# A change to a kernel

A Trainium2 kernel in raw Bass. Each change is traced through the code before it is run; then its result is given, and at the end why.

## The inputs

From the reference program:

~~~python
kernel_name = 'mk_perceiver_d1_seqx_r2_a6c956'
~~~

The reference program's inputs, by name, type and shape:

~~~text
x: float32 [8, 64, 512]
ctx_1024: float32 [8, 1601, 512]
L0_xattn_Wq: float32 [512, 512]
L0_xattn_bq: float32 [512]
L0_xattn_Wk: float32 [512, 512]
L0_xattn_bk: float32 [512]
L0_xattn_Wv: float32 [512, 512]
L0_xattn_bv: float32 [512]
L0_xattn_ln_gamma: float32 [512]
L0_xattn_ln_beta: float32 [512]
L0_attn_q_weight: float32 [512, 16, 32]
L0_attn_v_weight: float32 [512, 16, 32]
L0_attn_out_w: float32 [512, 512]
L0_attn_out_b: float32 [512]
L0_ffn_w_q: float32 [512, 512]
L0_ffn_w_k: float32 [512, 512]
L0_ffn_w_gate: float32 [512, 64]
L0_ffn_value_experts: float32 [8, 8, 512, 64]
L0_ffn_output_experts: float32 [8, 8, 64, 512]
~~~

## The kernel

This version passes the check below. Parts that the changes do not touch are left out, as marked.

~~~python
from contextlib import ExitStack
from math import sqrt
import concourse.bass as bass
from concourse import mybir
F32 = mybir.dt.float32
F32R = mybir.dt.float32r
BF16 = mybir.dt.bfloat16
ALU = mybir.AluOpType
ACT = mybir.ActivationFunctionType
AX_X = mybir.AxisListType.X
P = 128
MASKED = -1e30
LN_EPS = 1e-5
def perceiver_block(nc, a, out):
    B, S, D = a["x"].shape
    T = a["ctx_1024"].shape[1]
    N = B * S
    KC = D // P
    NT = N // P
    ROWS = 4
    CH = T // (P * ROWS)
    REM = T - CH * P * ROWS
    NSLOT = CH * ROWS + 1
# ... lines 24 to 27 left out
    NE = 8
# ... lines 29 to 34 left out
    with ExitStack() as ctx:
        def sb(name, shape, dt=F32):
            return ctx.enter_context(nc.sbuf_tensor(name, shape, dt))
        def sem(name):
            return ctx.enter_context(nc.semaphore(name))
        raw = sb("raw", [P, NSLOT, D])
        hi = sb("hi", [P, NSLOT, D], F32R)
        lo = sb("lo", [P, NSLOT, D], F32R)
# ... lines 43 to 45 left out
        g32 = sb("g32", [P, KC, D])
        mb = sb("mb", [P, KC, D])
        wk = sb("wk", [P, KC, D])
        kv = sb("kv", [P, B, D])
# ... lines 50 to 52 left out
        gh = sb("gh", [P, KC, D], F32R)
        gl = sb("gl", [P, KC, D], F32R)
# ... lines 55 to 64 left out
        cb = sb("cb", [P, KC, P])
# ... lines 66 to 81 left out
        cross = par
        g32f, ghf, glf = (t[:, :, :].rearrange("p k n -> p (k n)") for t in (g32, gh, gl))
        left, right, srow = raw[0:64, 12, :], raw[0:64, 11, :], raw[:, 10, :]
        wv_again = raw[:, 4:8, :]
        wv_raw = sx[:, 4:8, :]
        z = sx[:, 0:4, :]
        tmp = raw[:, 9:11, :]
        wg_raw = raw[:, 8, :].rearrange("p (k n) -> p k n", n=P)
        wg_hi = hi[:, 8, :].rearrange("p (k n) -> p k n", n=P)
        wg_lo = lo[:, 8, :].rearrange("p (k n) -> p k n", n=P)
# ... lines 92 to 96 left out
        gate_rep = [wk, g32]
# ... lines 98 to 101 left out
        gsc = raw[:, 11, :].rearrange("p (r n) -> p r n", r=2)
# ... lines 103 to 106 left out
        gmax = sb("gmax", [P, NT * H2])
        acc = ctx.enter_context(nc.psum_tensor("acc", [P, 3, 512], F32))
        mir = ctx.enter_context(nc.psum_tensor("mir", [P, 3, 512], F32))
        bank = [acc[:, n, :] for n in range(3)] + [mir[:, n, :] for n in range(3)] + [
# ... lines 111 to 116 stand in the diff
        c_mm, c_done, ld_bq = sem("c_mm"), sem("c_done"), sem("ld_bq")
        s_stats, s_aggr, s_var, s_rstd, s_norm = (
            [sem(f"{s}{n}") for n in range(4)] for s in ("s_stats", "s_aggr", "s_var", "s_rstd", "s_norm"))
        xT_mm, xT_hi, xT_lo = sem("xT_mm"), sem("xT_hi"), sem("xT_lo")
        w_hi, w_lo = sem("w_hi"), sem("w_lo")
        q_mm, q_done = sem("q_mm"), sem("q_done")
        ctx_hi, ctx_lo, ctx_sum, sum_out = (sem(s) for s in ("ctx_hi", "ctx_lo", "ctx_sum", "sum_out"))
        gram_mm, cr_act, cr_dve, g_up, mir_mm, g_add, gt_mm, gh_done, gl_done = (
            sem(s) for s in ("gram_mm", "cr_act", "cr_dve", "g_up", "mir_mm", "g_add", "gt_mm", "gh_done", "gl_done"))
        m_mm, m_done, kv_mm, kv_done = (sem(s) for s in ("m_mm", "m_done", "kv_mm", "kv_done"))
        half_ones, s_mm, srow_done, sT_mm, s_done, r_mm, pick_done = (
            sem(s) for s in ("half_ones", "s_mm", "srow_done", "sT_mm", "s_done", "r_mm", "pick_done"))
        bk_near, rk_near, rv_sum, right_near, rb_done, r2_mm, r2_done = (
            sem(s) for s in ("bk_near", "rk_near", "rv_sum", "right_near", "rb_done", "r2_mm", "r2_done"))
        att_mm, y_done, xb_done, z_done, x1_done, ob_done = (
            sem(s) for s in ("att_mm", "y_done", "xb_done", "z_done", "x1_done", "ob_done"))
        qq_done, qq_hi, qq_lo, vv_mm, vv_done, ones_done = (sem(s) for s in ("qq_done", "qq_hi", "qq_lo", "vv_mm", "vv_done", "ones_done"))
        d_mm, d_exp, d_kept, sqb_mm, sqb_done, nv_mm, sv_mm, num_out, sv_rz, rep_mm, sv_done = (
            sem(s) for s in ("d_mm", "d_exp", "d_kept", "sqb_mm", "sqb_done", "nv_mm", "sv_mm", "num_out", "sv_rz", "rep_mm", "sv_done"))
        lg_mm, mx_done, nm_done, e_done, eT_mm, eT_done = (
            sem(s) for s in ("lg_mm", "mx_done", "nm_done", "e_done", "eT_mm", "eT_done"))
        pT_mm, pT_hi, pT_lo, op_mm, x2_done = (sem(s) for s in ("pT_mm", "pT_hi", "pT_lo", "op_mm", "x2_done"))
        k_done, wg_hi_done, wg_lo_done, gl_mm, gT_done, gl2_mm, ge_done, g_step, gm_done = (
            sem(s) for s in ("k_done", "wg_hi_done", "wg_lo_done", "gl_mm", "gT_done", "gl2_mm", "ge_done", "g_step", "gm_done"))
        gmT_mm, gmT_done, gm_stored = (sem(s) for s in ("gmT_mm", "gmT_done", "gm_stored"))
        ld_rep = [sem("ld_rep0"), sem("ld_rep1")]
        ones64_done = sem("ones64_done")
        v_zero, v_mm, v_gated, v_added = (sem(s) for s in ("v_zero", "v_mm", "v_gated", "v_added"))
        den_mm, rden_done, rr_done, num_mm, oT_done = (sem(s) for s in ("den_mm", "rden_done", "rr_done", "num_mm", "oT_done"))
        o_mul, o_hi, o_lo, out_mm, fin, st_out = (sem(s) for s in ("o_mul", "o_hi", "o_lo", "out_mm", "fin", "st_out"))
# ... lines 147 to 165 left out
        def lower(t):
            return t[:, P:16 * P].rearrange("p (m n) -> p m n", m=3)[:, :, 2 * P:4 * P]
# ... lines 168 to 175 left out
        def head_block(t, c, j):
            return t[D1 * j:D1 * j + D1, D1 * c:D1 * c + D1]
        def by_head_of(t):
            return t.rearrange("p (c j d) -> p c j d", j=4, d=D1)
        def spread_heads(t):
            return t[:, 0:P].rearrange("p (c d) -> p c d", d=D1).unsqueeze(2).broadcast_to([P, KC, 4, D1])
        near_heads = headmask[:, :].rearrange("p (j d) -> p j d", d=D1).unsqueeze(1).broadcast_to([P, KC, 4, D1])
        def right_of(b):
            return raw[0:64, 4 + b, :] if b < B - 1 else psum_tmp[0:64, :]
# ... lines 185 to 193 left out
        def near_of(h):
            return kv[:, h % 12, :] if h % 12 < 8 else sx[:, h % 12 - 4, :]
# ... lines 196 to 199 left out
        def three(pe, dst, wh, wl, xh, xl, first, last):
            pe.matmul(dst, wh, xh, start=first, stop=False)
# ... lines 202 to 204 left out
        def _(sp):
            def load_ctx(b, c):
                r, k = chunk(c)
                if c < CH:
                    src = a["ctx_1024"][b, c * P * ROWS:(c + 1) * P * ROWS, :].rearrange("(p r) d -> p r d", r=ROWS)
# ... lines 210 to 216 stand in the diff
            load_ctx(0, 3)
            sp.dma_start(mb[:, :, :], blocks(a["WqT"])).then_inc(ld_wq, 16)
            sp.dma_start(bq[:, :], a["bq"].rearrange("(k p) -> p k", p=P), allow_slow_non_contiguous=True).then_inc(ld_bq, 16)
            sp.dma_start(kv[:, 0:4, :], blocks(a["qw"])).then_inc(ld_qv, 16)
            sp.dma_start(kv[:, 4:8, :], blocks(a["vw"])).then_inc(ld_qv, 16)
            def next_ctx(b, c):
                sp.wait_ge(ctx_sum, b * NADD + (SUMMED[c] - NADD))
                load_ctx(b, c)
            next_ctx(1, 0)
            sp.dma_start(wv_raw, blocks(a["WvT"])).then_inc(ld_wv, 16)
            next_ctx(1, 1)
            sp.dma_start(wk[:, :, :], blocks(a["WkT"])).then_inc(ld_wk, 16)
            next_ctx(1, 2)
            next_ctx(1, 3)
            with sp.Fori(2, B) as b:
                for c in range(CH + 1):
                    next_ctx(b, c)
            sp.wait_ge(ctx_lo, 4 * B)
            sp.wait_ge(ctx_sum, NADD * B)
            sp.dma_start(wv_again, blocks(a["WvT"])).then_inc(ld_wv2, 16)
            sp.dma_start(left[0:32, :], a["bk"].rearrange("(o d) -> o d", o=1).broadcast_to([32, D])).then_inc(ld_bk, 16)
            sp.dma_start(right, a["bv"].rearrange("(o d) -> o d", o=1).broadcast_to([64, D])).then_inc(ld_bv, 16)
            sp.dma_start(raw[:, half(0), :], blocks(a["qw"])).then_inc(ld_w[0], 16)
            sp.wait_ge(mir_mm, B)
            sp.wait_ge(g_add, 5 * B)
            for t, name in ((gamma, "gamma"), (beta, "beta"), (out_b, "out_b")):
                sp.dma_start(t, a[name].rearrange("(o d) -> o d", o=1).broadcast_to([P, D])).then_inc(ld_par, 16)
            sp.wait_ge(kv_mm, B)
            sp.dma_start(raw[:, half(1), :], blocks(a["owT"])).then_inc(ld_w[1], 16)
            sp.wait_ge(wg_hi_done, 1)
            sp.dma_start(wg_raw[:, :, 0:H2 * NE], blocks(a["wg"])).then_inc(ld_wg, 16)
            sp.wait_ge(w_lo, 3)
            sp.dma_start(raw[:, half(0), :], blocks(a["wq2"])).then_inc(ld_w[0], 16)
            sp.wait_ge(w_lo, 4)
            sp.dma_start(raw[:, half(1), :], blocks(a["wk2"])).then_inc(ld_w[1], 16)
            def load_expert(name, e, before):
                sp.wait_ge(w_lo, before)
                sp.dma_start(raw[:, half(e % 2), :], blocks(a[name][e])).then_inc(ld_w[e % 2], 16)
# ... lines 255 to 269 left out
            for e in range(NE):
                load_expert("oe", e, 5 + NE + e)
                if e >= 2:
                    if e == 2:
                        sp.wait_ge(rr_done, 1)
                    else:
                        sp.wait_ge(o_mul, parts(e - 2))
                    load_gates(e)
            outv = out.rearrange("b s d -> (b s) d").rearrange("(i p) d -> p i d", p=P)
            for i in range(NT):
                sp.wait_ge(fin, i + 1)
                sp.dma_start(outv[:, i, :], xres[:, i, :]).then_inc(st_out, 16)
            sp.wait_ge(st_out, 16 * NT)
        @block.gpsimd
        def _(pool):
            pool.memset(ident[:, :], 0.0).then_inc(consts, 1)
            pool.memset(identb[:, :], 0.0).then_inc(consts, 1)
            pool.memset(headmask[:, :], 1.0).then_inc(consts, 1)
            pool.memset(samepos[:, :], 0.0).then_inc(consts, 1)
            pool.memset(causal[:, :], 0.0).then_inc(consts, 1)
            pool.memset(ones[:, :], 1.0).then_inc(consts, 1)
# ... lines 291 to 298 left out
            pool.memset(expo[:, :], -0.5).then_inc(consts, 1)
            pool.memset(neghalf[:, :].bitcast(F32), -0.5).then_inc(consts, 1)
            tie4 = tie[:, :].rearrange("p (g e) -> p g e", e=NE)
            for e in range(NE):
                pool.memset(tie4[:, :, e], float(NE - e)).then_inc(consts, 1)
            pool.wait_ge(consts, 8 + NE)
            for m in (ident, identb):
                pool.affine_select(out=m[:, :], in_=m[:, :], compare_op=ALU.not_equal, fill=1.0, base=0,
                                   pattern=[[-1, P]], channel_multiplier=1).then_inc(consts, 1)
            hm = headmask[:, :].rearrange("p (h d) -> p h d", d=D1)
            pool.affine_select(out=hm, in_=hm, compare_op=ALU.is_ge, fill=0.0, base=0,
                               pattern=[[-D1, 4], [0, D1]], channel_multiplier=1).then_inc(consts, 1)
            pool.wait_ge(consts, 11 + NE)
            pool.affine_select(out=hm, in_=hm, compare_op=ALU.is_ge, fill=0.0, base=D1 - 1,
                               pattern=[[D1, 4], [0, D1]], channel_multiplier=-1).then_inc(consts, 1)
            def rstd_of(n, i):
                pool.wait_ge(s_var[n], i + 1)
                pool.tensor_tensor(rstd[:, i:i + 1], vareps[:, i:i + 1], expo[:, 0:1], ALU.pow).then_inc(s_rstd[n], 1)
            def sums(b, first):
# ... lines 318 to 324 stand in the diff
                    elif not first:
# ... lines 326 to 332 stand in the diff
                                       ALU.add).then_inc(ctx_sum, 1)
                    n += 1
            def masks():
# ... lines 336 to 354 left out
            with pool.Fori(1, B) as b:
# ... lines 356 to 384 left out
                    v = vals[:, i, :, :]
                    pool.tensor_tensor(v, v, tmp[:, i % 2, :].rearrange("p (h k) -> p h k", k=D2), ALU.add).then_inc(v_added, 1)
            with pool.Fori(0, NE) as e:
# ... lines 388 to 395 stand in the diff
                r, k = chunk(c)
                act.wait_ge(ld_ctx[c], b * 16 + 16)
# ... lines 398 to 425 stand in the diff
                               ACT.Copy).then_inc(gh_done, 1)
                act.activation(upper(ghf, 5 * P), upper(g32f, 5 * P), ACT.Copy).then_inc(gh_done, 1)
                act.activation(last_block(ghf), last_block(g32f), ACT.Copy).then_inc(gh_done, 1)
            def m_copy(b, ms=range(KC)):
# ... lines 430 to 456 stand in the diff
            m_copy(B - 2, (0,))
            act.wait_ge(sT_mm, 1)
            act.activation(scol[:, :, :].rearrange("p k (b r) -> p k b r", r=4),
                           bank[7][:, :].rearrange("p (k b r) -> p k b r", k=KC, b=B)[:, :, :, 0:4], ACT.Copy).then_inc(s_done, 1)
            m_copy(B - 2, (1,))
            w_high(W_Q1, 0, 1)
            m_copy(B - 2, (2,))
            def right_part(b):
                act.wait_ge(right_near, 1)
                act.activation(right_of(b), right, ACT.Copy, scale=batch_of[:, b:b + 1]).then_inc(rb_done, 1)
# ... lines 467 to 473 stand in the diff
            def xT_pair_high(n, h):
                for k in range(KC):
                    act.wait_ge(xT_mm, KC + KC * h + k + 1)
                    act.activation(gh[:, k, pair(h)], bank[xT_bank(n, k)][:, pair(h)], ACT.Copy).then_inc(xT_hi, 1)
# ... lines 478 to 482 left out
            for k in range(KC):
                act.wait_ge(q_mm, KC + k + 1)
                act.activation(regroup(qT[:, k, :]), q1_bank(k)[:, :].rearrange("p (t g q) -> p t g q", g=NG, q=16),
                               ACT.Copy).then_inc(q_done, 1)
# ... lines 487 to 489 left out
                act.activation(wvh[:, k, :], xn[:, k, :], ACT.Copy).then_inc(qq_hi, 1)
            act.wait_ge(sqb_mm, 1)
            act.activation(sqb[:, :, :], bank[3][:, 0:NG * H1].rearrange("p (g h) -> p g h", h=H1), ACT.Copy,
                           scale=-INV1).then_inc(sqb_done, 1)
            act.wait_ge(sqb_done, 1)
            def nearness(h):
# ... lines 496 to 498 left out
                for g in range(NG):
                    cols = slice(g * P, (g + 1) * P)
                    act.activation(near_of(h)[:, cols], bank[h % 6][:, cols], ACT.Exp,
                                   bias=sqb[:, g, h:h + 1], scale=2.0 * INV1).then_inc(d_exp, 1)
            def near_high(c):
                act.wait_ge(sv_done, c + 1)
                act.activation(wvh[:, c, :], mb[:, c, :], ACT.Copy).then_inc(pT_hi, 1)
            def near_out(c):
# ... lines 507 to 509 left out
                act.activation(xn[:, c % 2, :], num[:, :], ACT.Copy).then_inc(num_out, 1)
# ... lines 511 to 539 left out
            act.activation(gateT[0:H2 * NE, :], bank[0][0:H2 * NE, :], ACT.Copy).then_inc(gT_done, 1)
            for k in range(KC):
                act.wait_ge(q_mm, 2 * KC + k + 1)
                act.activation(qT[:, k, :], bank[4 + k][:, :], ACT.Copy, scale=SCALE2).then_inc(q_done, 1)
# ... lines 544 to 547 left out
            act.wait_ge(q_mm, 4 * KC)
            w_high(W_VE + 1, 1, 3)
            def expert_high(w, used):
                act.wait_ge(ld_w[w % 2], 16 * (3 + w // 2))
                act.wait_ge(used[0], used[1])
                act.activation(hi[:, half(w % 2), :], raw[:, half(w % 2), :], ACT.Copy).then_inc(w_hi, 1)
            for e in range(NE):
# ... lines 555 to 559 left out
                if e == 0:
                    act.wait_ge(gmT_mm, 1)
                    act.activation(gmT, bank[2][0:H2 * NE, :], ACT.Copy).then_inc(gmT_done, 1)
            def o_high(e, i):
                act.wait_ge(o_mul, NT * e + i + 1)
                act.activation((wvh, gh)[e][:, :, of_tile(i)], o_buf[e][:, :, of_tile(i)], ACT.Copy).then_inc(o_hi, 1)
# ... lines 566 to 572 left out
            for e in range(2, NE):
                expert_high(NE + e, (out_mm, e - 1))
                act.wait_ge(o_mul, parts(e))
                act.activation((wvh, gh)[e % 2][:, :, :], o_buf[e % 2][:, :, :], ACT.Copy).then_inc(o_hi, 1)
        @block.tensor
# ... lines 578 to 589 stand in the diff
                    pe.wait_ge(s_norm[(None, 2, 3)[n]], i + 1)
                    for k in range(KC):
                        mm = pe.transpose(bank[k][:, i * P:(i + 1) * P], xn[:, i, k * P:(k + 1) * P], ident[:, :])
                        if i == NT - 1:
                            mm.then_inc(xT_mm, 1)
            def first_transposes(part):
                if part == 0:
                    pe.wait_ge(consts, 12 + NE)
                else:
                    pe.wait_ge(xT_lo, 2)
                for k in (2 * part, 2 * part + 1):
                    for i in range(NT):
                        pe.wait_ge(s_norm[0], i + 1)
                        mm = pe.transpose(bank[xT_bank(0, k)][:, i * P:(i + 1) * P], xn[:, i, k * P:(k + 1) * P], ident[:, :])
                    mm.then_inc(xT_mm, 1)
# ... lines 605 to 615 stand in the diff
                    mm.then_inc(q_mm, 1)
            def project(wh, wl, banks, n):
                for c in range(KC):
                    for k in range(KC):
                        if c == 0:
                            pe.wait_ge(xT_lo, KC * (n + n // 2) + k + 1)
                        cols = slice(c * P, (c + 1) * P)
                        mm = three(pe, bank[banks + c][:, :], wh[:, k, cols], wl[:, k, cols],
# ... lines 624 to 638 stand in the diff
                        w = hi[0:kk, t, block[0]]
                        pe.matmul(acc[:, 0, 0:3 * P], w, hb[:, 0:3, :], start=start, stop=False, skip_group_check=True)
                        pe.matmul(acc[:, 0, P:3 * P], w, lb[:, 1:3, :], start=False, stop=stop, skip_group_check=True)
                        pe.matmul(mir[:, 2, 0:2 * P], w, lb[:, 0:4:3, :], start=start, stop=stop, skip_group_check=True)
                        w = hi[0:kk, t, block[1]]
                        pe.matmul(acc[:, 1, 0:3 * P], w, hb[:, 1:4, :], start=start, stop=False, skip_group_check=True)
                        pe.matmul(acc[:, 1, P:3 * P], w, lb[:, 2:4, :], start=False, stop=stop, skip_group_check=True)
# ... lines 646 to 652 stand in the diff
                        pe.matmul(acc[:, 2, 2 * P:4 * P], w, hb[:, 0:4:3, :], start=False, stop=stop, skip_group_check=True)
                        mm = pe.matmul(mir[:, 1, :], w, lb, start=start, stop=stop, skip_group_check=True)
                    mm.then_inc(gram_mm, 1)
            def mirror(b):
                pe.wait_ge(cr_act, b * 2 + 2)
                pe.wait_ge(cr_dve, b + 1)
                c2, c3 = cross[:, 0, :], cross[:, 1, :]
                blk = lambda row, n: row[:, n * P:(n + 1) * P]
                c01 = cross[:, 2, :]
                for m, row in enumerate(((blk(c01, 0), blk(c01, 2), blk(c2, 0)),
                                         (blk(c01, 3), blk(c2, 1), blk(c3, 1)),
                                         (blk(c2, 2), blk(c3, 2), blk(c01, 1), blk(c3, 3)))):
                    for n, src in enumerate(row):
                        mm = pe.transpose(mir[:, m, n * P:(n + 1) * P], src, ident[:, :])
                mm.then_inc(mir_mm, 1)
            def g_transposes(b):
                pe.wait_ge(g_add, b * 5 + 5)
                for n, (row, col) in enumerate(((3, 0), (0, 1), (0, 2), (1, 2), (1, 3), (2, 3))):
                    mm = pe.transpose(mir[:, n // 4, (n % 4) * P:(n % 4 + 1) * P], g32[:, row, col * P:(col + 1) * P], ident[:, :])
                mm.then_inc(gt_mm, 1)
            def m_part(b, m, first):
                if first and m == 0:
                    pe.wait_ge(w_lo, 2)
                    pe.wait_ge(q_done, KC)
# ... lines 677 to 684 stand in the diff
                    pe.wait_ge(m_done, b * 4 + m - 1)
                for k in range(KC):
                    rows = slice(m * P, (m + 1) * P)
                    mm = three(pe, bank[6 + m % 2][:, :], gh[:, k, rows], gl[:, k, rows], wvh[:, k, :], wvl[:, k, :],
                               k == 0, k == KC - 1)
                mm.then_inc(m_mm, 1)
            def kv_part(b):
                pe.wait_ge(m_done, b * 4 + 4)
                last = isinstance(b, int) and b == B - 1
                if last:
                    pe.wait_ge(rb_done, B)
                for c in range(KC):
                    for k in range(KC):
                        for j in range(4):
                            cols = slice(c * P + D1 * j, c * P + D1 * j + D1)
                            mm = pe.matmul(head_block(bank[6], c, j), wk[:, k, cols], mb[:, k, cols],
                                           start=(k == 0 and not (last and c)), stop=(k == KC - 1 and not last), skip_group_check=last)
                if last:
                    for c in range(KC):
                        for j in range(4):
                            cols = slice(c * P + D1 * j, c * P + D1 * j + D1)
                            mm = pe.matmul(head_block(bank[6], c, j), left[:, cols], right_of(b)[:, cols],
                                           start=False, stop=True, skip_group_check=True)
                mm.then_inc(kv_mm, 1)
            def kv_of(b, first, halfway, between):
                m_part(b, 0, first)
                m_part(b, 1, first)
                halfway()
                m_part(b, 2, first)
                m_part(b, 3, first)
# ... lines 715 to 725 stand in the diff
                gram(b, False)
                kv_of(b - 1, False, lambda: mirror(b), lambda: g_transposes(b))
            gram(B - 1, False)
            def row_sums():
# ... lines 730 to 742 left out
            def sum_rows():
                pe.wait_ge(g_up, 2 * B)
# ... lines 745 to 750 left out
            def rank2(b):
# ... lines 752 to 757 left out
                for c in range(KC):
                    cols = slice(c * P, (c + 1) * P)
                    mm = pe.matmul(bank[1 + b % 2][:, cols], left[:, cols], right_of(b)[:, cols], start=True, stop=True)
                mm.then_inc(r2_mm, 1)
            def attend(i):
                if i == 0:
                    pe.wait_ge(mir_mm, B)
                    pe.wait_ge(g_add, 5 * B)
# ... lines 766 to 773 left out
                for c in range(KC):
                    for b in (2 * i, 2 * i + 1):
                        cols = slice(c * P, (c + 1) * P)
# ... lines 777 to 807 left out
            def project_1(n):
                for c in range(KC):
                    if n == 0:
                        pe.wait_ge(y_done, (3, 2, 0, 4)[c])
                    for k in range(KC):
                        if c == 0:
                            pe.wait_ge(xT_lo, KC + KC * n + k + 1)
                        cols = slice(c * P, (c + 1) * P)
# ... lines 816 to 951 left out
            def queries_keys(w, c, b):
                for k in range(KC):
                    cols = slice(c * P, (c + 1) * P)
# ... lines 955 to 1031 left out
            def output_products(e):
                pe.wait_ge(w_lo, e + (7 + NE))
                bh, bl = ((wvh, wvl), (gh, gl))[e % 2]
                for i in range(NT):
# ... lines 1036 to 1041 left out
                    elif i == 0:
                        pe.wait_ge(o_lo, parts(e))
                    for k in range(KC):
                        rows = slice(i * P, (i + 1) * P)
                        mm = three(pe, bank[4 + i][:, :], bh[:, k, rows], bl[:, k, rows], hi[:, 4 * (e % 2) + k, :],
                                   lo[:, 4 * (e % 2) + k, :], e == 0 and k == 0, e == NE - 1 and k == KC - 1)
# ... lines 1048 to 1054 left out
        def _(dve):
# ... lines 1056 to 1060 left out
                dve.wait_ge(s_aggr[n], i + 1)
                dve.tensor_scalar(vareps[:, i:i + 1], mv[:, i, 1:2], LN_EPS, None, ALU.add).then_inc(s_var[n], 1)
            def norm_back(n, i):
                src = xn if n == 1 else xres
# ... lines 1065 to 1072 stand in the diff
                dve.wait_ge(q_mm, k + 1)
                dve.tensor_scalar(qT[:, k, :], bank[6 + k % 2][:, :], bq[:, k:k + 1], INV1, ALU.add, ALU.mult).then_inc(q_done, 1)
            def ctx_low(b, c):
                r, k = chunk(c)
                dve.wait_ge(ctx_hi, b * 4 + c + 1)
                dve.tensor_tensor(lo[0:k, r, :], raw[0:k, r, :], hi[0:k, r, :].bitcast(F32), ALU.subtract).then_inc(ctx_lo, 1)
            def cross_copy(b, first):
                dve.wait_ge(gram_mm, b * 4 + 4)
                if not first:
                    dve.wait_ge(mir_mm, b)
                dve.tensor_copy(cross[:, 2, :], mir[:, 2, :]).then_inc(cr_dve, 1)
            def g_sums(b, first):
                dve.wait_ge(g_up, b * 2 + 2)
                dve.wait_ge(cr_act, b * 2 + 2)
                dve.wait_ge(cr_dve, b + 1)
                g = g32f[:, 0:10 * P].rearrange("p (m n) -> p m n", m=2)[:, :, 0:P]
                dve.tensor_tensor(g, g, cross[:, 2, :].rearrange("p (m n) -> p m n", n=P)[:, 0:4:3, :], ALU.add).then_inc(g_add, 1)
                g = g32[:, 2, 2 * P:4 * P]
                dve.tensor_tensor(g, g, cross[:, 0, 2 * P:4 * P], ALU.add).then_inc(g_add, 1)
                g = g32[:, 3, :].rearrange("p (m n) -> p m n", n=P)[:, 0:4:3, :]
                dve.tensor_tensor(g, g, cross[:, 1, :].rearrange("p (m n) -> p m n", n=P)[:, 0:4:3, :], ALU.add).then_inc(g_add, 1)
                dve.wait_ge(g_add, b * 5 + 3)
                dve.wait_ge(mir_mm, b + 1)
                g = upper(g32f, 5 * P)
                dve.tensor_tensor(g, g, mir[:, :, 0:3 * P], ALU.add).then_inc(g_add, 1)
                g = last_block(g32f)
                dve.tensor_tensor(g, g, mir[:, 2, 3 * P:4 * P], ALU.add).then_inc(g_add, 1)
            def gl_low(b):
                dve.wait_ge(gh_done, b * 3 + 1)
                dve.tensor_tensor(lower(glf), mir[:, 0:2, :].rearrange("p m n -> p (m n)")[:, 0:6 * P].rearrange("p (m n) -> p m n", m=3),
                                  lower(ghf).bitcast(F32), ALU.subtract).then_inc(gl_done, 1)
                dve.wait_ge(g_add, b * 5 + 5)
                dve.wait_ge(gh_done, b * 3 + 3)
                dve.tensor_tensor(upper(glf, 5 * P), upper(g32f, 5 * P), upper(ghf, 5 * P).bitcast(F32), ALU.subtract).then_inc(gl_done, 1)
                dve.tensor_tensor(last_block(glf), last_block(g32f), last_block(ghf).bitcast(F32), ALU.subtract).then_inc(gl_done, 1)
            def kv_copy(b):
                dve.wait_ge(kv_mm, b + 1)
                dve.tensor_tensor(by_head_of(kv[:, b, :]), spread_heads(bank[6]), near_heads, ALU.mult).then_inc(kv_done, 1)
# ... lines 1111 to 1150 stand in the diff
                ctx_low(b + 1, 0)
                sum_copy(b)
                g_sums(b, False)
                gl_low(b)
                kv_copy(b - 1)
            for c in range(1, 4):
                ctx_low(B - 1, c)
            def w_low(n, slot):
                dve.wait_ge(w_hi, n + 3)
                dve.tensor_tensor(lo[:, half(slot), :], raw[:, half(slot), :], hi[:, half(slot), :].bitcast(F32),
                                  ALU.subtract).then_inc(w_lo, 1)
            sum_copy(B - 1)
            cross_copy(B - 1, False)
            g_sums(B - 1, False)
            dve.wait_ge(ld_bk, 16)
            top, low = slice(0, 32), slice(32, 64)
            dve.tensor_tensor(by_tile(left[top, :]), by_tile(left[top, :]), near4(top), ALU.mult).then_inc(bk_near, 1)
# ... lines 1168 to 1170 left out
            dve.scalar_tensor_tensor(out=right[top, :], in0=right[top, :], scalar=float(T), in1=bank[0][top, :],
                                     op0=ALU.mult, op1=ALU.add).then_inc(rv_sum, 1)
            dve.tensor_tensor(by_tile(left[low, :]), by_tile(bank[0][low, :]), near4(low), ALU.mult).then_inc(rk_near, 1)
            dve.wait_ge(rv_sum, 1)
            dve.wait_ge(pick_done, 3)
            dve.tensor_tensor(by_tile(right), by_tile(right), near4(slice(0, 64)), ALU.mult).then_inc(right_near, 1)
            gl_low(B - 1)
            kv_copy(B - 2)
            def rank2_add(b):
                dve.wait_ge(r2_mm, b + 1)
                dve.wait_ge(kv_done, b + 1)
                dve.tensor_tensor(kv[:, b, :], kv[:, b, :], bank[1 + b % 2][:, :], ALU.add).then_inc(r2_done, 1)
# ... lines 1183 to 1403 left out
def kernel(x, ctx_1024, L0_xattn_Wq, L0_xattn_bq, L0_xattn_Wk, L0_xattn_bk, L0_xattn_Wv, L0_xattn_bv,
# ... lines 1405 to 1409 left out
    D = x.shape[-1]
# ... lines 1411 to 1432 left out
~~~

## The check

Each version is built for the chip and then run in the instruction-level simulator with its race detector on. The run must end, and the outputs must be finite and agree with the reference within bounds. A version can fail by a data race, a semaphore race, a deadlock, NaN or inf, wrong values, a read of memory that it has not written, or a refusal by the build. The simulator fills memory that was never written with NaN and refuses most reads of bytes that still belong to an earlier tile. The race detector takes semaphore waits and drains, with what follows from them, as order. Queue order serves between TensorE's matmuls and transposes, except in the row-tile case below; on another engine it does not order a compute instruction's write after an earlier compute instruction's read, whatever the distance. It also counts as data races, when nothing orders them, two engines on one PSUM bank and 32-partition quadrant, reads included; two matmuls from different row tiles of one tiling mode into one bank and quadrant; and two Pool instructions in which different Q7 cores both read or both write the same 16 partitions, the cores being counted from each operand's start partition. A wait on an engine's compute instruction covers its earlier compute instructions. Most reads of SBUF or PSUM bytes last written under another tensor's name are refused, padding included.

## Change 1, to the kernel above

~~~diff
--- before.py
+++ after.py
@@ -111,6 +111,8 @@
             ctx.enter_context(nc.psum_tensor(f"bank{n}", [P, 512], F32)) for n in (6, 7)]
         ld_x, ld_qv, ld_wq, ld_wv, ld_wk, ld_par = (sem(s) for s in ("ld_x", "ld_qv", "ld_wq", "ld_wv", "ld_wk", "ld_par"))
         ld_ctx = [sem(f"ld_ctx{c}") for c in range(CH + 1)]
+        ld_first = [sem(f"ld_first{t}") for t in range(ROWS - 1)]
+        first_hi, first_lo = sem("first_hi"), sem("first_lo")
         ld_bk, ld_bv, ld_wv2, ld_wg = (sem(s) for s in ("ld_bk", "ld_bv", "ld_wv2", "ld_wg"))
         ld_w = [sem("ld_w0"), sem("ld_w1")]
         consts, bfconst = sem("consts"), sem("bfconst")
@@ -210,7 +212,9 @@
                 else:
                     src = a["ctx_1024"][b, CH * P * ROWS:T, :].rearrange("p (r d) -> p r d", r=1)
                 sp.dma_start(raw[0:k, r, :], src).then_inc(ld_ctx[c], 16)
-            load_ctx(0, 0)
+            for t in range(ROWS):
+                sp.dma_start(raw[:, t:t + 1, :], a["ctx_1024"][0, 0:P * ROWS, :].rearrange("(p r) d -> p r d", r=ROWS)[:, t:t + 1, :]
+                             ).then_inc(ld_first[t] if t < ROWS - 1 else ld_ctx[0], 16)
             load_ctx(0, 1)
             sp.dma_start(xres[:, :, :], a["x"].rearrange("b s d -> (b s) d").rearrange("(i p) d -> p i d", p=P)).then_inc(ld_x, 16)
             load_ctx(0, 2)
@@ -318,7 +322,11 @@
                 n = 0
                 for t in range(1, NSLOT):
                     c, k = (t // ROWS, P) if t < CH * ROWS else (CH, REM)
-                    if t % ROWS == 0 or t == 1:
+                    if first and t == 1:
+                        pool.wait_ge(ld_first[0], 16)
+                    if first and t < ROWS - 1:
+                        pool.wait_ge(ld_first[t], 16)
+                    elif t % ROWS == 0 or t == 1 or first and t == ROWS - 1:
                         pool.wait_ge(ld_ctx[c], b * 16 + 16)
                     if t > 1:
                         pool.wait_ge(ctx_sum, b * NADD + n)
@@ -326,7 +334,7 @@
                         pool.wait_ge(sum_out, b)
                     if t in SUMMED:
                         pool.wait_ge(ctx_lo, b * 4 + c + 1)
-                    if first and t == ROWS:
+                    if first and t == 2 * ROWS:
                         for i in range(NT):
                             rstd_of(0, i)
                     pool.tensor_tensor(psum_tmp[0:k, :], (raw[:, 0, :] if t == 1 else psum_tmp[0:k, :]), raw[0:k, t, :],
@@ -388,8 +396,8 @@
                 add_values(e)
         @block.scalar
         def _(act):
-            def xT_high(n):
-                for k in range(KC):
+            def xT_high(n, ks=range(KC)):
+                for k in ks:
                     act.wait_ge(xT_mm, KC * (n + n // 2) + k + 1)
                     act.activation(gh[:, k, :], bank[xT_bank(n, k)][:, :], ACT.Copy).then_inc(xT_hi, 1)
             def ctx_high(b, c, first):
@@ -398,28 +406,32 @@
                 if not first:
                     act.wait_ge(gram_mm, b * 4 + c - 3)
                 act.activation(hi[0:k, r, :], raw[0:k, r, :], ACT.Copy).then_inc(ctx_hi, 1)
-            def cross_rows(b, first):
+            def first_high(c, t):
+                if c == 0 and t < ROWS - 1:
+                    act.wait_ge(ld_first[t], 16)
+                else:
+                    act.wait_ge(ld_ctx[c], 16)
+                r = ROWS * c + t
+                act.activation(hi[:, r, :], raw[:, r, :], ACT.Copy).then_inc(first_hi if t < ROWS - 1 else ctx_hi, 1)
+            def cross_rows(b):
                 act.wait_ge(gram_mm, b * 4 + 4)
-                if not first:
-                    act.wait_ge(mir_mm, b)
-                    act.wait_ge(g_add, b * 5)
+                act.wait_ge(mir_mm, b)
+                act.wait_ge(g_add, b * 5)
                 for m in range(2):
                     act.activation(cross[:, m, :], bank[3 + m][:, :], ACT.Copy).then_inc(cr_act, 1)
                 if isinstance(b, int) and b == B - 1:
                     act.wait_ge(s_mm, 1)
                     act.activation(srow, bank[7][:, :], ACT.Copy).then_inc(srow_done, 1)
-                if not first:
-                    act.wait_ge(gh_done, b * 3)
-                    act.wait_ge(gl_done, b * 3)
-                    act.wait_ge(gt_mm, b)
+                act.wait_ge(gh_done, b * 3)
+                act.wait_ge(gl_done, b * 3)
+                act.wait_ge(gt_mm, b)
+                upper_copy()
+            def upper_copy():
                 act.activation(upper(g32f, 5 * P), acc[:, :, 0:3 * P], ACT.Copy).then_inc(g_up, 1)
                 act.activation(last_block(g32f), acc[:, 2, 3 * P:4 * P], ACT.Copy).then_inc(g_up, 1)
-            def gh_high(b, first):
-                if first:
-                    act.wait_ge(q_mm, KC)
-                else:
-                    act.wait_ge(m_mm, b * 4)
-                    act.wait_ge(gl_done, b * 3)
+            def gh_high(b):
+                act.wait_ge(m_mm, b * 4)
+                act.wait_ge(gl_done, b * 3)
                 act.wait_ge(g_add, b * 5 + 5)
                 act.wait_ge(gt_mm, b + 1)
                 act.activation(lower(ghf), mir[:, 0:2, :].rearrange("p m n -> p (m n)")[:, 0:6 * P].rearrange("p (m n) -> p m n", m=3),
@@ -430,27 +442,45 @@
                 for m in ms:
                     act.wait_ge(m_mm, b * 4 + m + 1)
                     act.activation(mb[:, m, :], bank[6 + m % 2][:, :], ACT.Copy).then_inc(m_done, 1)
-            for c in range(4):
-                ctx_high(0, c, True)
+            for c in range(3):
+                for t in range(ROWS):
+                    first_high(c, t)
+            ctx_high(0, 3, True)
             act.wait_ge(ld_wq, 16)
             act.activation(wvh[:, :, :], mb[:, :, :], ACT.Copy).then_inc(w_hi, 1)
-            xT_high(0)
-            cross_rows(0, True)
+            xT_high(0, (0, 1))
+            act.wait_ge(gram_mm, 4)
+            for m in range(2):
+                act.activation(cross[:, m, :], bank[3 + m][:, :], ACT.Copy).then_inc(cr_act, 1)
+            xT_high(0, (2, 3))
+            upper_copy()
             ctx_high(1, 0, False)
+            ctx_high(1, 1, False)
+            act.wait_ge(gt_mm, 1)
+            act.activation(lower(g32f), mir[:, 0:2, :].rearrange("p m n -> p (m n)")[:, 0:6 * P].rearrange("p (m n) -> p m n", m=3),
+                           ACT.Copy).then_inc(gh_done, 1)
+            ctx_high(1, 2, False)
             act.wait_ge(ld_wv, 16)
             act.wait_ge(q_mm, KC)
             act.activation(wvh[:, :, :], wv_raw, ACT.Copy).then_inc(w_hi, 1)
-            gh_high(0, True)
-            with act.Fori(1, B - 1) as b:
+            act.wait_ge(gh_done, 1)
+            act.wait_ge(g_add, 5)
+            act.activation(gh[:, :, :], g32[:, :, :], ACT.Copy).then_inc(gh_done, 2)
+            ctx_high(1, 3, False)
+            cross_rows(1)
+            ctx_high(2, 0, False)
+            m_copy(0)
+            gh_high(1)
+            with act.Fori(2, B - 1) as b:
                 for c in range(1, 4):
                     ctx_high(b, c, False)
-                cross_rows(b, False)
+                cross_rows(b)
                 ctx_high(b + 1, 0, False)
                 m_copy(b - 1)
-                gh_high(b, False)
+                gh_high(b)
             for c in range(1, 4):
                 ctx_high(B - 1, c, False)
-            cross_rows(B - 1, False)
+            cross_rows(B - 1)
             def w_high(n, slot, count):
                 act.wait_ge(ld_w[slot], 16 * count)
                 act.activation(hi[:, half(slot), :], raw[:, half(slot), :], ACT.Copy).then_inc(w_hi, 1)
@@ -467,7 +497,7 @@
             for b in range(4):
                 right_part(b)
             m_copy(B - 2, (3,))
-            gh_high(B - 1, False)
+            gh_high(B - 1)
             for b in range(4, B):
                 right_part(b)
             m_copy(B - 1)
@@ -578,12 +608,12 @@
         def _(pe):
             def value_query_products():
                 pe.wait_ge(ld_qv, 32)
-                pe.wait_ge(q_done, KC)
+                pe.wait_ge(g_up, 2)
                 for c in range(KC):
                     for k in range(KC):
                         for j in range(4):
                             cols = slice(c * P + D1 * j, c * P + D1 * j + D1)
-                            mm = pe.matmul(head_block(bank[7], c, j), kv[:, k, cols], kv[:, 4 + k, cols], start=(k == 0), stop=(k == KC - 1))
+                            mm = pe.matmul(head_block(bank[0], c, j), kv[:, k, cols], kv[:, 4 + k, cols], start=(k == 0), stop=(k == KC - 1))
                 mm.then_inc(c_mm, 1)
             def transposes(n):
                 for i in range(NT):
@@ -605,11 +635,12 @@
             def first_queries(part):
                 if part == 0:
                     pe.wait_ge(w_lo, 1)
-                    pe.wait_ge(xT_lo, KC)
                 for c in (2 * part, 2 * part + 1):
                     if part:
                         pe.wait_ge(q_done, c - 1)
                     for k in range(KC):
+                        if c == 0:
+                            pe.wait_ge(xT_lo, max(KC - 1, k + 1))
                         cols = slice(c * P, (c + 1) * P)
                         mm = three(pe, bank[6 + c % 2][:, :], wvh[:, k, cols], wvl[:, k, cols], gh[:, k, :], gl[:, k, :],
                                    k == 0, k == KC - 1)
@@ -624,15 +655,24 @@
                                    gh[:, k, :], gl[:, k, :], k == 0, k == KC - 1)
                     mm.then_inc(q_mm, 1)
             def gram(b, first):
+                second = isinstance(b, int) and b == 1
                 for c in range(CH + 1):
-                    if first and c >= 2:
-                        first_transposes(c - 2)
+                    if first and c == CH:
+                        first_transposes(0)
                     r, kk = chunk(c)
-                    pe.wait_ge(ctx_lo, b * 4 + c + 1)
+                    if not first or c == CH:
+                        pe.wait_ge(ctx_lo, b * 4 + c + 1)
                     for t in range(r.start, r.stop):
+                        if first and c < CH:
+                            if t < r.stop - 1:
+                                pe.wait_ge(first_lo, (ROWS - 1) * c + t - r.start + 1)
+                            else:
+                                pe.wait_ge(ctx_lo, c + 1)
                         start, stop = t == 0, t == NSLOT - 1
                         if start and not first:
                             pe.wait_ge(g_add, b * 5)
+                        if start and second:
+                            pe.wait_ge(c_done, 1)
                         block = [slice(m * P, (m + 1) * P) for m in range(KC)]
                         hb = hi[0:kk, t, :].rearrange("p (j n) -> p j n", n=P)
                         lb = lo[0:kk, t, :].rearrange("p (j n) -> p j n", n=P)
@@ -646,7 +686,9 @@
                         pe.matmul(mir[:, 2, 2 * P:4 * P], w, lb[:, 0:2, :], start=False, stop=stop, skip_group_check=True)
                         w = hi[0:kk, t, block[2]]
                         pe.matmul(acc[:, 2, 0:2 * P], w, hb[:, 2:4, :], start=start, stop=stop, skip_group_check=True)
-                        if start and not first:
+                        if start and second:
+                            pe.wait_ge(gh_done, 1)
+                        elif start and not first:
                             pe.wait_ge(gl_done, b * 3 - 2)
                         pe.matmul(mir[:, 0, :], w, lb, start=start, stop=stop, skip_group_check=True)
                         w = hi[0:kk, t, block[3]]
@@ -677,8 +719,6 @@
                     pe.wait_ge(ld_wk, 16)
                 if m == 0:
                     pe.wait_ge(gl_done, b * 3 + 3)
-                if first and m == 1:
-                    pe.wait_ge(c_done, 1)
                 if not first and m == 0:
                     pe.wait_ge(kv_done, b)
                 if not (first and m < 2):
@@ -715,11 +755,12 @@
                 between()
                 kv_part(b)
             gram(0, True)
+            first_transposes(1)
+            mirror(0)
             first_queries(0)
-            mirror(0)
+            g_transposes(0)
+            value_query_products()
             first_queries(1)
-            value_query_products()
-            g_transposes(0)
             gram(1, False)
             kv_of(0, True, lambda: mirror(1), lambda: g_transposes(1))
             with pe.Fori(2, B - 1) as b:
@@ -1065,8 +1106,8 @@
                 dve.wait_ge(s_rstd[n], i + 1)
                 dve.tensor_scalar(xn[:, i, :], src[:, i, :], mv[:, i, 0:1], rstd[:, i:i + 1],
                                   ALU.subtract, ALU.mult).then_inc(s_norm[n], 1)
-            def xT_low(n):
-                for k in range(KC):
+            def xT_low(n, ks=range(KC)):
+                for k in ks:
                     dve.wait_ge(xT_hi, KC * (n + n // 2) + k + 1)
                     dve.tensor_tensor(gl[:, k, :], bank[xT_bank(n, k)][:, :], gh[:, k, :].bitcast(F32), ALU.subtract).then_inc(xT_lo, 1)
             def query_copy(k):
@@ -1111,40 +1152,60 @@
             def sum_copy(b):
                 dve.wait_ge(ctx_sum, b * NADD + NADD)
                 dve.tensor_scalar(sx[:, b, :], psum_tmp[:, :], 1.0, None, ALU.mult).then_inc(sum_out, 1)
-            ctx_low(0, 0)
-            ctx_low(0, 1)
+            def first_low(c, t):
+                if t < ROWS - 1:
+                    dve.wait_ge(first_hi, (ROWS - 1) * c + t + 1)
+                else:
+                    dve.wait_ge(ctx_hi, c + 1)
+                r = ROWS * c + t
+                dve.tensor_tensor(lo[:, r, :], raw[:, r, :], hi[:, r, :].bitcast(F32), ALU.subtract
+                                  ).then_inc(first_lo if t < ROWS - 1 else ctx_lo, 1)
+            for c in range(2):
+                for t in range(ROWS):
+                    first_low(c, t)
             dve.wait_ge(ld_x, 16)
             for i in range(NT):
                 norm_front(0, i)
             for i in range(NT):
+                first_low(2, i)
                 norm_back(0, i)
-            ctx_low(0, 2)
             ctx_low(0, 3)
             dve.wait_ge(w_hi, 1)
             dve.tensor_tensor(wvl[:, :, :], mb[:, :, :], wvh[:, :, :].bitcast(F32), ALU.subtract).then_inc(w_lo, 1)
-            xT_low(0)
+            xT_low(0, (0, 1))
             cross_copy(0, True)
+            xT_low(0, (2, 3))
+            sum_copy(0)
+            g_sums(0, True)
             dve.wait_ge(ld_bq, 16)
             query_copy(0)
+            ctx_low(1, 0)
             query_copy(1)
-            ctx_low(1, 0)
-            g_sums(0, True)
+            dve.wait_ge(c_mm, 1)
+            dve.wait_ge(consts, 12 + NE)
+            dve.tensor_tensor(by_head_of(cb[:, :, :].rearrange("p k n -> p (k n)")), spread_heads(bank[0]), near_heads,
+                              ALU.mult).then_inc(c_done, 1)
+            ctx_low(1, 1)
             query_copy(2)
             query_copy(3)
+            ctx_low(1, 2)
             dve.wait_ge(w_hi, 2)
             dve.tensor_tensor(wvl[:, :, :], wv_raw, wvh[:, :, :].bitcast(F32), ALU.subtract).then_inc(w_lo, 1)
-            sum_copy(0)
-            gl_low(0)
-            dve.wait_ge(c_mm, 1)
-            dve.wait_ge(consts, 12 + NE)
-            dve.tensor_tensor(by_head_of(cb[:, :, :].rearrange("p k n -> p (k n)")), spread_heads(bank[7]), near_heads,
-                              ALU.mult).then_inc(c_done, 1)
+            dve.wait_ge(gh_done, 3)
+            dve.tensor_tensor(gl[:, :, :], g32[:, :, :], gh[:, :, :].bitcast(F32), ALU.subtract).then_inc(gl_done, 3)
+            ctx_low(1, 3)
             sub = ident[0:64, 0:64]
             dve.tensor_reduce(hm4[:, :], sub.rearrange("p (n j) -> p j n", j=4), AX_X, ALU.add).then_inc(pick_done, 1)
             dve.tensor_reduce(which[:, :], sub.rearrange("p (n j) -> p n j", j=4), AX_X, ALU.add).then_inc(pick_done, 1)
             dve.wait_ge(pick_done, 2)
             dve.tensor_tensor(batch_of[:, :], which[:, 0:B], which[:, B:2 * B], ALU.add).then_inc(pick_done, 1)
-            with dve.Fori(1, B - 1) as b:
+            cross_copy(1, False)
+            ctx_low(2, 0)
+            sum_copy(1)
+            g_sums(1, False)
+            gl_low(1)
+            kv_copy(0)
+            with dve.Fori(2, B - 1) as b:
                 for c in range(1, 4):
                     ctx_low(b, c)
                 cross_copy(b, False)
~~~

### Trace

1. The hunks, in order.
- Semaphores: `ld_first[0..2]`, `first_hi` and `first_lo` are added.
- SP: chunk 0 of batch 0 becomes four slot DMAs. The first three post to `ld_first[t]` and slot 3 to `ld_ctx[0]`.
- Pool: waits for slots 0 to 2 change, and `rstd_of(0, i)` moves from t=4 to t=8.
- ACT: `xT_high` takes `ks`, `first_high` works per slot, and batch 0's cross, upper and gh work is written out. Batch 1 is peeled and `Fori` starts at 2. `gh_done` rises by 1 then 2.
- PE: the value/query product moves from bank 7 to `bank[0]` (acc bank 0). `first_queries` waits on `xT_lo` per k, gram(0) waits per slot, gram(1) waits on `c_done` and `gh_done`, and the opening is reordered.
- DVE: `first_low`, split `xT_low`, reordered batch 0, `gl_done` +3 in one step, batch 1 peeled.

2. Slot loads. `raw[:, 12, :]` is used and `load_ctx(0, 3)` exists, so CH=3 and NSLOT=13. Pool at t=1 waits `ld_first[0]` and `ld_first[1]`, at t=2 `ld_first[2]`, and at t=3 the `elif` gives `ld_ctx[0]` >= 16. Slot 0 is read only at t=1, and is covered. ACT `first_high(0,t)` waits the matching semaphore. DVE reads raw only after `first_hi` or `ctx_hi`, so the load reaches it through ACT.

3. Can `next_ctx(1,0)` overwrite raw slots 0 to 3 too early? It waits on `ctx_sum` at `SUMMED[0]`. The definition of SUMMED is left out; its uses fit 3, 7, 11, 12. Pool's t=3 add waits `ctx_lo` >= 1, which is posted by `first_low(0,3)`, itself behind `ctx_hi` >= 1. A wait on an engine's compute instruction covers earlier compute instructions of that engine, so the readers of slots 0 to 2 are covered as well. Closed.

4. Per-slot gram. For c=0 the waits are `first_lo` 1,2,3 then `ctx_lo` 1; for c=1 they are 4,5,6 and `ctx_lo` 2; for c=2, 7,8,9 and `ctx_lo` 3. Chunk 3 waits `ctx_lo` 4. DVE posts 3 per chunk on `first_lo`, 9 in all. ACT posts `first_hi` likewise, and DVE waits 3c+t+1. All match.

5. Does the moved rstd make a cycle? DVE runs `first_low(2,i)` then `norm_back(0,i)`, which waits on Pool's `s_rstd`. Pool reaches t=8 after t=7, whose `ctx_lo` >= 2 comes from `first_low(1,3)`, ahead of the norms. With SUMMED at 3,7,11,12, t=8 has no `ctx_lo` 3 wait; `ctx_lo` 3 is asked at t=11, after rstd. No cycle. `first_transposes(0)` now precedes gram's last chunk and waits on `s_norm[0]`, which none of PE's later work feeds.

6. Banks of the first transposes. `xT_bank` is left out; gram keeps all six acc and mir banks and part 1 waits `xT_lo` 2, which fits banks 6,7,6,7. PE runs part 0, last chunk, then part 1 after `xT_lo` >= 2. DVE's `xT_low(0,(0,1))` needs only `xT_hi` 2, which ACT posts before its `gram_mm` wait. First queries c=0 wait `max(3,k+1)`: 3,3,3,4. Bank 6 (k=2) is released by 3, and bank 7 (k=3) by 4 before c=1 writes it. `gh[:,3]` is read only after 4. Closed.

7. Mirror(0) waits `cr_act` 2 and `cr_dve` 1: ACT has read mir 0 and 1, DVE mir 2. Then `g_sums(0)` waits `g_up` 2 and `mir_mm` 1, and `g_transposes(0)` waits `g_add` 5 before rewriting mir 0 and 1. DVE's `sum_copy(0)` comes before `g_sums` and needs 12 sums, which need `ctx_lo` 4, already issued. No cycle.

8. Product in `bank[0]`. PE waits `g_up` >= 2, so ACT's read of acc bank 0 is over. Each c group finishes over k before the next starts; the four j lie in separate quadrants, and the start flag clears bits, not data (the Trainium skill, PSUM page). DVE reads after `c_mm` 1 and posts `c_done`; gram(1) waits `c_done` 1 before its first acc write. Bank 7 is next used by queries c=3 behind `q_done` 2, and by m_part(0,1) after `q_done` KC. The removed `c_done` wait there guarded only the old place.

9. Is all of g32 written before `gh[:, :, :]` copies it? `lower` gives blocks 3,4, 8,9 and 13,14. The definition of `upper` is left out, but its use with stride 5P and 3P-wide blocks fits 0-2, 5-7, 10-12, with 15 as last. That makes sixteen. The transpose pairs (3,0),(0,1),(0,2),(1,2),(1,3),(2,3) land in blocks 3,4,8,9,13,14, in that order. ACT waits `gh_done` 1 for its own write and `g_add` 5 for DVE's. gh and gl held x; `q_mm` KC is awaited before gh, and DVE inherits it through `gh_done` 3. Batch 1's upper copy waits `gh_done` 3, `gl_done` 3 and `gt_mm` 1. Closed.

10. Gram(1) and mir. `mir[:, 2]` is written after `g_add` 5. `mir[:, 0]` and `mir[:, 1]` follow `gh_done` >= 1, the only reader now being ACT's lower copy, since gl is formed from g32. Closed.

11. Cycles over ACT, DVE and PE. ACT issues ctx_high(1,0) and (1,1) (`gram_mm` 1 and 2, loads behind sums 3 and 7), then waits `gt_mm` 1, needing DVE only as far as g_sums(0). DVE's ctx_low(1,0) and ctx_low(1,1) need those two copies. PE's queries c=2,3 need `q_done` 1 and 2; query_copy(1) follows ctx_low(1,0). The `c_mm` wait is fed by PE before first_queries(1). ACT's `q_mm` 4 follows. DVE's ctx_low(1,3) comes after `gh_done` 3, which needs no gram(1) result. All progress.

12. Overwriting hi and lo for batch 1: ctx_high waits `gram_mm` c+1; that matmul followed all slot waits. DVE's lo write inherits it through `ctx_hi`.

13. Peeled batch 1: ACT runs ctx_high(1,3), cross_rows(1), ctx_high(2,0), m_copy(0), gh_high(1). DVE runs cross_copy(1), ctx_low(2,0), sum_copy(1), g_sums(1), gl_low(1), kv_copy(0). mirror(1) needs `cr_act` 4 and `cr_dve` 2; m_part(0,2) needs `m_done` 1; gl_low(1) waits `gh_done` 4 and 6. Per-batch totals remain 3 for gh and gl, 2 for g_up, 5 for g_add, so loop formulas at b=2 hold. kv_copy(0) overwrites `kv[:,0]` after `kv_mm`, behind the product that read it.

14. Steps of 2 and 3: waiters ask `gh_done` 1, 3, 4 and `gl_done` 3, 4, all consistent with jumps 1 to 3 and 0 to 3. The Trainium skill speaks of compute semaphores going up by 1, so whether the builder takes a larger step is the one open point. Five more semaphores keep the visible list under the 256 on the core, of which some are reserved. The new operands are SBUF or PSUM reads on ACT and DVE with fp32 data, which is legal.

15. No fault found. The riskiest new access is gram(1)'s write to acc bank 0 and mir bank 0 after the relocated product and lower copy; `pe.wait_ge(c_done, 1)` and `pe.wait_ge(gh_done, 1)` close it. The forecast is a pass, with residual doubt on the multi-step increments and the unseen definitions.

Verdict before the run: it passes the check (chance of passing: 83 in 100).

### Result

The version passed the check. It also gave the right result on a Trainium2 chip.

## Why change 1 passed

A near version failed with a data race:

~~~text
PsumBankConflict: PSUM bank conflict (core 0): PE WRITE(bank6) and the earlier Activation READ(bank6) both use PSUM bank 6, partitions 0-31, and nothing orders them: the earlier instruction is Activation instruction #19 and engine PE is only synchronized with Activation instructions through #18.
Prior Instruction I-528 : ACT Activation wait:S[xT_mm]>=3 out=[dt.float32r@gh_set+1024:[[2048, 128], [1, 512]]] in=[dt.float32@bank6_set:[[512, 128], [1, 512]], 0, 1, 0] func=ActivationFunctionType.Copy  update:S[xT_hi]++1
[cut]
~~~

From that version to this one:

~~~diff
--- before.py
+++ after.py
@@ -641,5 +641,5 @@
                     for k in range(KC):
                         if c == 0:
-                            pe.wait_ge(xT_lo, k + 1)
+                            pe.wait_ge(xT_lo, max(KC - 1, k + 1))
                         cols = slice(c * P, (c + 1) * P)
                         mm = three(pe, bank[6 + c % 2][:, :], wvh[:, k, cols], wvl[:, k, cols], gh[:, k, :], gl[:, k, :],
~~~

The tightest place is the first query matmul. `first_queries(0)` writes `bank[6 + c % 2]`, bank 6 for c=0. The third x transpose (k=2) also lies in bank 6, and ACT and DVE must still read it. Asking only `xT_lo` >= 1 at k=0 leaves those reads open.

The near version had `pe.wait_ge(xT_lo, k + 1)`. Its message names PE's write to bank 6 and Activation #19, which waits `xT_mm` >= 3 and writes `gh` at offset 1024, that is k=2. PE was ordered only through #18. Counting ACT's instructions gives 12 `first_high`, one `ctx_high`, one `wvh`, two transposes and two `cross` copies. #18 is therefore the second `cross` copy, likely covered by `mirror(0)` through `cr_act` >= 2.

`max(KC - 1, k + 1)` asks 3 at once. `xT_lo` 3 is posted by DVE's own read of bank 6, after `xT_hi` >= 3, which is #19. Bank 7 (k=3) is freed by the wait for 4 at c=0, k=3, before c=1 writes it.

The rule comes from the check's statement and the message: two engines on one PSUM bank and quadrant must be ordered. The skill's PSUM page states the same hazard for the chip. The near version on a chip: not run.

The trace in hindsight. The forecast was right. Step 6 decided it: it recounts the waits as 3, 3, 3, 4 and frees bank 6 at 3 and bank 7 at 4.

Step 6 inferred `xT_bank`, whose definition is left out; the message confirms bank 6 for k=2. Steps 3, 5 and 11 rested on an inferred `SUMMED`, and step 9 on an inferred `upper`; the pass is consistent with both but does not print them. The open doubt of step 14, increments of 2 and 3 on compute semaphores, is settled for this kernel: the build took them, and the run on the chip gave the right result.

To carry over. When one wait for all of an operand is split into waits per piece, check whether the old wait also freed the PSUM bank of the output: here the first write needed the bank's last reader, k=2, and not just its own operand, k=0.
